# A change to a kernel

A Trainium2 kernel in raw Bass for eight cores. Each change is traced through the code before it is run; then its result is given, and at the end why.

## The inputs

From the reference program:

~~~python
kernel_name = 'mk_seq_postln_d1_jaxref_1024_752de4'
def setup_inputs(seed: int = 0):
    np.random.seed(seed)
    _w = jnp.asarray
    def _L0_attn_setup():
        import jax, jax.numpy as jnp
        import numpy as np
        D_MODEL = 1024
        B, S = (4, 4096)
        def _linear_scan(x_scan, a):
            def combine(l, r):
                al, xl = l
                ar, xr = r
                return (al * ar, ar * xl + xr)
            _, h = jax.lax.associative_scan(combine, (a, x_scan), axis=1)
            return h
        key = jax.random.key(seed)
        ks = jax.random.split(key, 4)
        scale = 1.0 / np.sqrt(D_MODEL)
        return {'x': jax.random.normal(ks[0], (B, S, D_MODEL), dtype=jnp.float32), 'Wg': jax.random.normal(ks[1], (D_MODEL, D_MODEL), dtype=jnp.float32) * scale, 'bg': jnp.zeros((D_MODEL,), dtype=jnp.float32), 'Wv': jax.random.normal(ks[2], (D_MODEL, D_MODEL), dtype=jnp.float32) * scale, 'bv': jnp.zeros((D_MODEL,), dtype=jnp.float32), 'Wd': jax.random.normal(ks[3], (D_MODEL, D_MODEL), dtype=jnp.float32) * scale, 'bd': jnp.ones((D_MODEL,), dtype=jnp.float32)}
    _L0_attn_in = _L0_attn_setup()
    def _L0_ffn_setup():
        import jax, jax.numpy as jnp
        import numpy as np
        DIM = 1024
        def _reference_tuple_inner(x, W_r, W_k, W_v, mu_r, mu_k):
            B, T, C = x.shape
            x_prev = jnp.concatenate([jnp.zeros((B, 1, C), x.dtype), x[:, :-1, :]], axis=1)
            xr = mu_r * x + (1.0 - mu_r) * x_prev
            xk = mu_k * x + (1.0 - mu_k) * x_prev
            r = jax.nn.sigmoid(jnp.einsum('btc,dc->btd', xr, W_r))
            k = jnp.einsum('btc,dc->btd', xk, W_k)
            k_act = jnp.square(jax.nn.relu(k))
            out = r * jnp.einsum('btc,dc->btd', k_act, W_v)
            new_state = x[:, -1, :]
            return (out, new_state)
        key = jax.random.key(seed)
        ks = jax.random.split(key, 6)
        B, T, C = (8, 2048, DIM)
        x = jax.random.normal(ks[0], (B, T, C), dtype=jnp.float32)
        s = 1.0 / np.sqrt(C)
        W_r = jax.random.uniform(ks[1], (C, C), jnp.float32, -s, s)
        W_k = jax.random.uniform(ks[2], (C, C), jnp.float32, -s, s)
        W_v = jax.random.uniform(ks[3], (C, C), jnp.float32, -s, s)
        mu_r = jax.random.uniform(ks[4], (C,), jnp.float32)
        mu_k = jax.random.uniform(ks[5], (C,), jnp.float32)
        return {'x': x, 'W_r': W_r, 'W_k': W_k, 'W_v': W_v, 'mu_r': mu_r, 'mu_k': mu_k}
    _L0_ffn_in = _L0_ffn_setup()
    _d = {
        "L0_attn_x": _L0_attn_in["x"],
        "L0_attn_Wg": _L0_attn_in["Wg"],
        "L0_attn_bg": _L0_attn_in["bg"],
        "L0_attn_Wv": _L0_attn_in["Wv"],
        "L0_attn_bv": _L0_attn_in["bv"],
        "L0_attn_Wd": _L0_attn_in["Wd"],
        "L0_attn_bd": _L0_attn_in["bd"],
        "L0_ffn_W_r": _L0_ffn_in["W_r"],
        "L0_ffn_W_k": _L0_ffn_in["W_k"],
        "L0_ffn_W_v": _L0_ffn_in["W_v"],
        "L0_ffn_mu_r": _L0_ffn_in["mu_r"],
        "L0_ffn_mu_k": _L0_ffn_in["mu_k"],
    }
    _x0 = _d["L0_attn_x"]
    _d["L0_attn_x"] = jax.random.normal(jax.random.fold_in(jax.random.key(seed), 1), (8, 4096, 1024), dtype=_x0.dtype)
    del _x0
    return _d
~~~

## The kernel

This version passes the check below. Parts that the changes do not touch are left out, as marked.

~~~python
import contextlib
import numpy as np
import concourse.bass as bass
import concourse.mybir as mybir
from concourse.bass_utils import run_bass_kernel_spmd
F32 = mybir.dt.float32
BF16 = mybir.dt.bfloat16
AF = mybir.ActivationFunctionType
ALU = mybir.AluOpType
D = 1024
NB = 8
T = 8
N = 512
SEQ = T * N
EPS = 1e-5
LAST = T - 1
H = N // 2
UNITS = [(t, k) for t in range(T) for k in range(NB)]
UIDX = {tk: u for u, tk in enumerate(UNITS)}
NU = len(UNITS)
NSLOT = NU + NB * T
END = NSLOT
STAT_AT = {t: 8 * t + 11 for t in range(T)}
STAT_AT.update({T + t: NU + 8 * t + (11 if t < T - 2 else 10) for t in range(T - 1)})
Q_STATS = {s: q for q, s in STAT_AT.items()}
Q_FIRST = {s + 1: q for q, s in STAT_AT.items()}
Q_SECOND = {s + 2: q for q, s in STAT_AT.items()}
Q_THIRD = {s + 3: q for q, s in STAT_AT.items()}
Q_FOURTH = {s + 4: q for q, s in STAT_AT.items()}
SUM_AT = {}
SQ_AT = {}
ADD1_AT = {}
ADD2_AT = {}
ADD3_AT = {}
for t in range(T):
    at = STAT_AT[t]
    free = STAT_AT[t - 1] + 1 if t else 0
    squares = (at - 8, at - 6, at - 3, at - 3)
    for k in range(4):
        SUM_AT.setdefault(max(free, UIDX[(t, 4 + k)] + 1), []).append((t, k))
        SQ_AT.setdefault(squares[k], []).append((t, k))
        if t < LAST:
            SUM_AT.setdefault(NU + 8 * t + 8, []).append((T + t, k))
            SQ_AT.setdefault(NU + 8 * t + (7, 8, 9, 9)[k], []).append((T + t, k))
    ADD1_AT[at - 3] = t
    ADD2_AT[at - 2] = t
    ADD3_AT[at - 1] = t
    if t < LAST:
        ADD1_AT[NU + 8 * t + 8] = T + t
        ADD2_AT[STAT_AT[T + t] - 1] = T + t
        ADD3_AT[STAT_AT[T + t] - 1] = T + t
MIX_AT = {}
for t in range(1, T):
    for k in range(NB):
        at = (2, 2, 3, 3, 4, 4, 5, 5) if t == 1 else (1, 2, 2, 3, 3, 4, 5, 5)
        MIX_AT.setdefault(NU + 8 * (t - 1) + at[k], []).append((t, k))
W_AT = {20 + 3 * i: (i // 4, i % 4) for i in range(12)}
ZUSE = {t: (t % 2, t // 2 + 1) for t in range(T)}
def build_nc():
    nc = bass.Bass("TRN2", target_bir_lowering=False)
    xt = nc.dram_tensor("xt", [T, 2, 128, 4 * N], F32, kind="ExternalInput").ap()
    wg_d = nc.dram_tensor("wg", [NB, 128, 1024], F32, kind="ExternalInput").ap()
    wv_d = nc.dram_tensor("wv", [NB, 128, 1024], F32, kind="ExternalInput").ap()
    wd_d = nc.dram_tensor("wd", [NB, 128, 1024], F32, kind="ExternalInput").ap()
    wr_d = nc.dram_tensor("wr", [NB, 128, 1024], F32, kind="ExternalInput").ap()
    wk_d = nc.dram_tensor("wk", [NB, 128, 1024], F32, kind="ExternalInput").ap()
    wo_d = nc.dram_tensor("wvf", [NB, 128, 1024], F32, kind="ExternalInput").ap()
    bpk_d = nc.dram_tensor("bpk", [128, 40], F32, kind="ExternalInput").ap()
    yt = nc.dram_tensor("yt", [T, 128, NB * N], F32, kind="ExternalOutput").ap()
    y1d = nc.dram_tensor("y1d", [128, NB * SEQ], F32, kind="Internal").ap()
    y1d3 = y1d.rearrange("p (k n) -> p k n", k=NB)
    es = contextlib.ExitStack()
    with es:
        def sb(name, shape, dt, stack=es):
            return stack.enter_context(nc.sbuf_tensor(name, shape, dt))
        wrb = sb("wrb", [128, 8192], BF16)
        wkb = sb("wkb", [128, 8192], BF16)
        wob = sb("wob", [128, 8192], BF16)
        z0 = sb("z0", [128, NB * (N + 1)], F32)
        z1 = sb("z1", [128, NB * (N + 1)], F32)
        xbf = [sb("xbf0", [128, NB * N], BF16), sb("xbf1", [128, NB * N], BF16)]
        xra = sb("xra", [128, NB * N], BF16)
        y1a = sb("y1a", [128, NB * (N + 1)], F32)
        muy = sb("muy", [128, 2 * N], F32)
        omu = sb("omu", [128, 16], F32)
        zs = sb("zs", [128, 4 * N], BF16)
# ... lines 87 to 90 left out
        bpk = sb("bpk_s", [128, 40], F32)
        ones = sb("ones", [128, 128], BF16)
# ... lines 93 to 95 left out
        wgb = sb("wgb", [128, 8192], BF16, part_a)
        wvb = sb("wvb", [128, 8192], BF16, part_a)
        wdb = sb("wdb", [128, 8192], BF16, part_a)
        xres = sb("xres", [128, 4 * N], F32, part_a)
        sg = sb("sg", [128, 2 * N], F32, part_a)
# ... lines 101 to 107 left out
        bank = [es.enter_context(nc.psum_tensor(f"b{i}", [128, N], F32)) for i in range(6)]
        psm = es.enter_context(nc.psum_tensor("psm", [128, N], F32))
        psq = es.enter_context(nc.psum_tensor("psq", [128, N], F32))
        def sem(name):
            return es.enter_context(nc.semaphore(name))
        s_const, s_bpk = sem("const"), sem("bpk_in")
        s_wa = [[sem(f"w{g}{k}_in") for g in "gvd"] for k in range(NB)]
        s_xf = [sem(f"xf{k}_in") for k in range(NB)]
        s_xc = sem("x0_cast")
        s_wr, s_wk, s_wo = sem("wr_in"), sem("wk_in"), sem("wo_in")
        s_xbf = [sem(f"xbf{i}_in") for i in range(3)]
        s_xres = [sem(f"xres{i}_in") for i in range(4)]
        s_st = [[sem(f"z{i}_out{h}") for h in range(2)] for i in range(2)]
        s_y1 = [sem(f"y1_{k}_in") for k in range(NB)]
        s_yo = [[sem(f"y{i}_out{h}") for h in range(2)] for i in range(2)]
        s_trio, s_grp, s_stat = sem("trio"), sem("grp"), sem("stat")
        s_sg, s_tv, s_sd = sem("sg_done"), sem("tv_done"), sem("sd_done")
        s_msq, s_rs, s_zq = sem("msq"), sem("rs"), sem("zq_done")
        s_rl, s_kab, s_r = sem("rl_done"), sem("kab_done"), sem("r_done")
        s_xs, s_scan, s_var, s_sub, s_app = sem("xs"), sem("scan"), sem("var_done"), sem("sub"), sem("app")
        s_myk, s_myr, s_xk, s_xr, s_om = sem("muy_k"), sem("muy_r"), sem("xk_mix"), sem("xr_mix"), sem("om")
        s_aff, s_car, s_z, s_zs, s_res = sem("aff"), sem("car"), sem("z_add"), sem("zs_done"), sem("res_add")
        s_rend, s_zsv, s_end_st, s_end_sq = sem("res_end"), sem("zs_end"), sem("end_stat"), sem("end_msq")
        s_end_var, s_end_ln, s_end_rs = sem("end_var"), sem("end_ln"), sem("end_rs")
        s_end_sub, s_end_app, s_end_out = sem("end_sub"), sem("end_app"), sem("end_out")
        s_omu, s_zero = sem("omu"), sem("y1_zero")
        s_add1, s_add2, s_add3, s_zqs = sem("sq_add1"), sem("sq_add2"), sem("sq_add3"), sem("zqs_done")
        block = es.enter_context(nc.Block())
        zqb = zq[:, :].bitcast(BF16)
        xf = y1a[:, 0:NB * N]
        y1buf = [y1a, z0]
        xk = [xra, xbf[1]]
        xr = [xbf[0], xrb]
        xin = [xbf[0], xbf[1], xra]
        def blk(t, k):
            return t[:, k * N:(k + 1) * N]
        def ring(t, i, n):
            return t[:, (i % n) * N:(i % n + 1) * N]
        def zcols(q, lo, hi):
            if q >= T:
                return rb[(q - T) % 2][:, lo * N:hi * N]
            return (z0, z1)[ZUSE[q][0]][:, lo * N:hi * N]
        def z3(q, h):
            return zcols(q, 4 * h, 4 * h + 4).rearrange("p (k n) -> p k n", k=4)
        def y1now(t, k):
            return y1buf[t % 2][:, k * (N + 1) + 1:(k + 1) * (N + 1)]
        def half1(k, h):
            first = k * (N + 1) + 1 + h * H
            return y1buf[LAST % 2][:, first:first + H]
        def y1prev(t, k):
            return y1buf[t % 2][:, k * (N + 1):k * (N + 1) + N]
        rend = rb[LAST % 2]
        endv = var
        pm = (psm, bank[(24 * LAST + 32) % 6])
        pq = (psq, bank[(24 * LAST + 33) % 6])
        def cols(h):
            return slice(h * H, (h + 1) * H)
        def half(t, k, h):
            return t[:, k * N + h * H:k * N + (h + 1) * H]
        def halves(t, k, n, h):
            return t[:, k * N:(k + n) * N].rearrange("p (k n) -> p k n", k=n)[:, :, h * H:(h + 1) * H]
        def over4(t):
            return bass.AP(t, 0, [[N, 128], [0, 4], [1, H]])
        mean4 = bass.AP(psm, 0, [[N, 128], [0, 4], [1, N]])
        rstd4 = bass.AP(psq, 0, [[N, 128], [0, 4], [1, N]])
        def wt(w, k, kc):
            return w[:, (k * 8 + kc) * 128:(k * 8 + kc + 1) * 128]
        @block.sync
        def _(sp):
            for k in range(NB):
                sp.dma_start(out=blk(xf, k), in_=xt[0, k // 4][:, (k % 4) * N:(k % 4 + 1) * N]).then_inc(s_xf[k], 16)
            sp.dma_start(out=bpk[:, :], in_=bpk_d).then_inc(s_bpk, 16)
            def load_res(u):
                t, k = UNITS[u]
                sp.wait_ge(s_z, u - 3 if u >= 12 else u - 7)
                sp.dma_start(out=ring(xres, u, 4), in_=xt[t, k // 4][:, (k % 4) * N:(k % 4 + 1) * N]).then_inc(s_xres[u % 4], 16)
            def load_y1(t, k):
                b, n = ZUSE[t]
                sp.wait_ge(s_st[b][k // 4], 16 * n)
                if t == 0:
                    sp.wait_ge(s_zero, 1)
                    sp.dma_start(out=y1now(0, k), in_=y1d3[:, k, 0:N]).then_inc(s_y1[k], 16)
                    return
                b, n = ZUSE[t - 1]
                sp.wait_ge(s_st[b][k // 4], 16 * n)
                if t == 1:
                    sp.wait_ge(s_st[0][0], 16 * ZUSE[6][1])
                    sp.wait_ge(s_st[0][1], 16 * ZUSE[6][1])
                else:
                    sp.wait_ge(s_res, 8 * (t - 2) + k + 1)
                sp.dma_start(out=y1buf[t % 2][:, k * (N + 1):(k + 1) * (N + 1)],
                             in_=y1d3[:, k, t * N - 1:(t + 1) * N]).then_inc(s_y1[k], 16)
            def store(q, h):
                sp.wait_ge(s_app, 2 * q + h + 1)
                if q < T:
                    sp.dma_start(out=y1d3[:, 4 * h:4 * h + 4, q * N:(q + 1) * N],
                                 in_=z3(q, h)).then_inc(s_st[ZUSE[q][0]][h], 16)
                else:
                    sp.dma_start(out=yt[q - T][:, 4 * h * N:(4 * h + 4) * N],
                                 in_=zcols(q, 4 * h, 4 * h + 4)).then_inc(s_yo[(q - T) % 2][h], 16)
            for s in range(END):
                if 8 <= s + 3 < NU:
                    load_res(s + 3)
                if s in Q_THIRD:
                    store(Q_THIRD[s], 0)
                if s in Q_FOURTH:
                    store(Q_FOURTH[s], 1)
                if s == 44:
                    for k in range(NB):
                        load_y1(0, k)
                if s == NU - 1:
                    for k in range(NB):
                        load_y1(1, k)
                if s >= NU + 7:
                    t, j = (s - NU - 7) // 8 + 2, (s - NU - 7) % 8
                    if t < T and j < 3:
                        for k in ((0, 1), (2, 3, 4), (5, 6, 7))[j]:
                            load_y1(t, k)
            yl = yt[LAST].rearrange("p (k n) -> p k n", k=NB)
            for h in range(2):
                for j in range(2):
                    sp.wait_ge(s_end_app, 2 * h + j + 1)
                    sp.dma_start(out=yl[:, 4 * j:4 * j + 4, cols(h)],
                                 in_=halves(rend, 4 * j, 4, h)).then_inc(s_end_out, 16)
            for i in range(2):
                for h in range(2):
                    sp.wait_ge(s_yo[i][h], 16 * (T // 2 - i))
            sp.wait_ge(s_end_out, 64)
        @block.gpsimd
        def _(g):
            def load_x(t, h):
                if t >= 3:
                    last = UIDX[(t - 3, NB - 1)]
                    g.wait_ge(s_trio, 3 * last + 3)
                g.dma_start(out=xin[t % 3][:, 4 * h * N:(4 * h + 4) * N], in_=xt[t, h]).then_inc(s_xbf[t % 3], 16)
            def load_wa(k):
                cols = slice(k * 1024, (k + 1) * 1024)
                g.dma_start(out=wgb[:, cols], in_=wg_d[k]).then_inc(s_wa[k][0], 16)
                g.dma_start(out=wvb[:, cols], in_=wv_d[k]).then_inc(s_wa[k][1], 16)
                g.dma_start(out=wdb[:, cols], in_=wd_d[k]).then_inc(s_wa[k][2], 16)
            load_wa(0)
            g.wait_ge(s_xf[4], 16)
            for k in range(1, 4):
                load_wa(k)
            def affine(u):
                g.wait_ge(s_sd, u + 1)
                g.tensor_scalar(out=ring(aa, u, 2), in0=ring(aa, u, 2), scalar1=0.998, scalar2=0.001,
                                op0=ALU.mult, op1=ALU.add).then_inc(s_aff, 1)
            def z_add(u):
                t, k = UNITS[u]
                g.wait_ge(s_scan, u + 1)
                zb = zcols(t, k, k + 1)
                g.tensor_copy(out=carry[:, k:k + 1], in_=zb[:, N - 1:N]).then_inc(s_car, 1)
                g.wait_ge(s_car, u + 1)
                if t == 0:
                    residual = blk(xf, k)
                else:
                    g.wait_ge(s_xres[u % 4], 16 * (u // 4 - 1))
                    residual = ring(xres, u, 4)
                g.tensor_tensor(out=zb, in0=zb, in1=residual, op=ALU.add).then_inc(s_z, 1)
            def pair_sum(q, k):
                if q < T:
                    g.wait_ge(s_z, UIDX[(q, 4 + k)] + 1)
                else:
                    g.wait_ge(s_res, 8 * (q - T) + 4 + k + 1)
                if q >= 1:
                    g.wait_ge(s_stat, q)
                g.tensor_tensor(out=blk(zs, k), in0=zcols(q, k, k + 1), in1=zcols(q, 4 + k, 5 + k),
                                op=ALU.add).then_inc(s_zs, 1)
            def res_add(t, k):
                g.wait_ge(s_om, 8 * t + k + 1)
                zb = blk(rb[t % 2], k)
                g.tensor_tensor(out=zb, in0=zb, in1=y1now(t, k), op=ALU.add).then_inc(s_res, 1)
            for s in range(END):
# ... lines 282 to 285 left out
                if NU < s <= NSLOT:
                    t, j = (s - 1 - NU) // 8, (s - 1 - NU) % 8
                    for i in range(3 * j, 3 * j + 3):
                        if i >= 16 and t < LAST:
                            res_add(t, i - 16)
                for q, k in SUM_AT.get(s, ()):
                    pair_sum(q, k)
                if s in (0, 1, 3, 4):
                    load_wa({0: 4, 1: 5, 3: 6, 4: 7}[s])
                if s in (2, 6, 9, 17, 25, 33, 41):
                    t = {2: 1, 6: 2, 9: 3, 17: 4, 25: 5, 33: 6, 41: 7}[s]
                    load_x(t, 0)
                    load_x(t, 1)
                if s == 12:
                    g.wait_ge(s_z, 8)
                    g.memset(bass.AP(y1a, 0, [[NB * (N + 1), 128], [N + 1, NB]]), 0.0).then_inc(s_zero, 1)
                if s in W_AT:
                    of, c = W_AT[s]
                    cols_c = slice(c * 2048, (c + 1) * 2048)
                    if of == 0:
                        g.dma_start(out=wrb[:, cols_c].rearrange("p (k n) -> p k n", k=2), in_=wr_d[2 * c:2 * c + 2].rearrange("k p n -> p k n")).then_inc(s_wr, 16)
                    elif of == 1:
                        g.dma_start(out=wob[:, cols_c].rearrange("p (k n) -> p k n", k=2), in_=wo_d[2 * c:2 * c + 2].rearrange("k p n -> p k n")).then_inc(s_wo, 16)
                    else:
                        g.dma_start(out=wkb[:, cols_c].rearrange("p (k n) -> p k n", k=2), in_=wk_d[2 * c:2 * c + 2].rearrange("k p n -> p k n")).then_inc(s_wk, 16)
            def res_half(j):
                h, k = j // 8, j % 8
                g.wait_ge(s_om, 8 * LAST + j + 1)
                zb = half(rend, k, h)
                g.tensor_tensor(out=zb, in0=zb, in1=half1(k, h), op=ALU.add).then_inc(s_res, 1)
            def pair_half(h, k):
                g.wait_ge(s_res, 8 * LAST + 8 * h + 4 + k + 1)
                g.tensor_tensor(out=half(zs, k, h), in0=half(rend, k, h), in1=half(rend, 4 + k, h),
                                op=ALU.add).then_inc(s_zs, 1)
            for h in range(2):
                for k in range(NB - h):
                    res_half(8 * h + k)
                    if h == 1 and 4 <= k < 6:
                        pair_half(h, k - 4)
        @block.scalar
        def _(a):
            a.wait_ge(s_bpk, 16)
            a.wait_ge(s_const, 4)
            def evac(u):
                t, k = UNITS[u]
                b = 3 * (u % 2)
                if u >= 2:
                    a.wait_ge(s_scan, u - 1)
                a.wait_ge(s_trio, 3 * u + 1)
                a.activation(out=ring(sg, u, 2), in_=bank[b][:, :], func=AF.Sigmoid,
                             bias=bpk[:, k:k + 1]).then_inc(s_sg, 1)
                a.wait_ge(s_trio, 3 * u + 2)
                a.activation(out=bank[b + 1][:, :], in_=bank[b + 1][:, :], func=AF.Tanh,
                             bias=bpk[:, 8 + k:9 + k]).then_inc(s_tv, 1)
                a.wait_ge(s_trio, 3 * u + 3)
                a.activation(out=ring(aa, u, 2), in_=bank[b + 2][:, :], func=AF.Sigmoid,
                             bias=bpk[:, 16 + k:17 + k]).then_inc(s_sd, 1)
            def square(q, p):
                if q < T:
                    a.wait_ge(s_z, UIDX[(q, 2 * p + 1)] + 1)
                else:
                    a.wait_ge(s_res, 8 * (q - T) + 2 * p + 2)
                if p >= 2:
                    a.wait_ge(s_add1, q + 1)
                elif q >= 1:
                    a.wait_ge(s_zqs, q)
                a.activation(out=zq[:, (p % 2) * 2 * N:(p % 2 + 1) * 2 * N], in_=zcols(q, 2 * p, 2 * p + 2),
                             func=AF.Square).then_inc(s_zq, 1)
            def square_mean(q):
                a.wait_ge(s_stat, q + 1)
                a.activation(out=var[:, :], in_=psm[:, :], func=AF.Square).then_inc(s_msq, 1)
            def rstd(q):
                a.wait_ge(s_var, q + 1)
                a.activation(out=var[:, :], in_=var[:, :], func=AF.Ln, bias=eps[:, 0:1]).then_inc(s_msq, 1)
                a.wait_ge(s_msq, 2 * q + 2)
                a.activation(out=psq[:, :], in_=var[:, :], func=AF.Exp, scale=-0.5).then_inc(s_rs, 1)
            def relu(n):
                t, k = n // 8, n % 8
                gidx = 24 * t + k
                a.wait_ge(s_grp, gidx + 1)
                if n >= 2:
                    a.wait_ge(s_kab, n - 1)
                else:
                    a.wait_ge(s_scan, NU)
                a.activation(out=ring(rl, n, 2), in_=bank[gidx % 6][:, :], func=AF.Relu).then_inc(s_rl, 1)
            def relu_square(n):
                t, k = n // 8, n % 8
                a.wait_ge(s_rl, n + 1)
                if t >= 2:
                    a.wait_ge(s_grp, 24 * (t - 2) + 24)
                a.activation(out=blk(kab[t % 2], k), in_=ring(rl, n, 2), func=AF.Square).then_inc(s_kab, 1)
            def gate(n):
                t, k = n // 8, n % 8
                gidx = 24 * t + 8 + k
                a.wait_ge(s_grp, gidx + 1)
                if t >= 2:
                    a.wait_ge(s_yo[t % 2][k // 4], 16 * (t // 2))
                a.activation(out=blk(rb[t % 2], k), in_=bank[gidx % 6][:, :], func=AF.Sigmoid).then_inc(s_r, 1)
            def muy_k(t, k):
                a.wait_ge(s_y1[k], 16 * (t + 1))
                if t == 1 and k < 2:
                    a.wait_ge(s_xr, 8)
                elif 8 * t + k >= 2:
                    a.wait_ge(s_xk, 8 * t + k - 1)
                a.activation(out=ring(muy, k, 2), in_=y1now(t, k), func=AF.Copy,
                             scale=bpk[:, 32 + k:33 + k]).then_inc(s_myk, 1)
            def muy_r(t, k):
                a.wait_ge(s_y1[k], 16 * (t + 1))
                if t == 0 and k < 2:
                    a.wait_ge(s_xk, 8)
                elif t == 1 and k < 2:
                    a.wait_ge(s_scan, NU)
                else:
                    a.wait_ge(s_xr, 8 * t + k - 1)
                a.activation(out=ring(muy2 if t else muy, k, 2), in_=y1now(t, k), func=AF.Copy,
                             scale=bpk[:, 24 + k:25 + k]).then_inc(s_myr, 1)
            for s in range(END):
                if s in Q_FIRST:
# ... lines 404 to 428 left out
            def square_half(h, k, n, added, count):
                a.wait_ge(added, count)
                if h == 0 and k == 0:
                    a.wait_ge(s_stat, 2 * T - 1)
                a.activation(out=halves(zqb, k, n, h), in_=halves(rend, k, n, h), func=AF.Square).then_inc(s_zq, 1)
            def statistics(h):
                a.wait_ge(s_end_st, h + 1)
                a.activation(out=endv[:, cols(h)], in_=pm[h][:, 0:H], func=AF.Square).then_inc(s_end_sq, 1)
                a.wait_ge(s_end_var, h + 1)
                a.activation(out=endv[:, cols(h)], in_=endv[:, cols(h)], func=AF.Ln,
                             bias=eps[:, 0:1]).then_inc(s_end_ln, 1)
                a.wait_ge(s_end_ln, h + 1)
                a.activation(out=pq[h][:, 0:H], in_=endv[:, cols(h)], func=AF.Exp,
                             scale=-0.5).then_inc(s_end_rs, 1)
# ... lines 443 to 450 left out
        @block.vector
        def _(v):
            v.memset(ones[:, :], 1.0 / D).then_inc(s_const, 1)
            v.memset(zs[:, 0:N], 0.0).then_inc(s_const, 1)
            v.memset(carry[:, :], 0.0).then_inc(s_const, 1)
            v.memset(eps[:, :], EPS).then_inc(s_const, 1)
            for k in range(NB):
                v.wait_ge(s_xf[k], 16)
                v.tensor_copy(out=blk(xbf[0], k), in_=blk(xf, k)).then_inc(s_xc, 1)
            v.wait_ge(s_bpk, 16)
            v.wait_ge(s_const, 4)
            v.tensor_scalar(out=omu[:, :], in0=bpk[:, 24:40], scalar1=-1.0, scalar2=1.0,
                            op0=ALU.mult, op1=ALU.add).then_inc(s_omu, 1)
            v.wait_ge(s_omu, 1)
            def product(u):
                b = 3 * (u % 2)
                v.wait_ge(s_sg, u + 1)
                v.wait_ge(s_tv, u + 1)
                v.tensor_tensor(out=ring(sg, u, 2), in0=ring(sg, u, 2), in1=bank[b + 1][:, :],
                                op=ALU.mult).then_inc(s_xs, 1)
            def scan(u):
                t, k = UNITS[u]
                v.wait_ge(s_aff, u + 1)
                v.wait_ge(s_xs, u + 1)
                if t >= 1:
                    v.wait_ge(s_car, UIDX[(t - 1, k)] + 1)
                b, n = ZUSE[t]
                if n >= 2:
                    v.wait_ge(s_st[b][k // 4], 16 * (n - 1))
                v.tensor_tensor_scan(out=zcols(t, k, k + 1), data0=ring(aa, u, 2), data1=ring(sg, u, 2),
                                     initial=carry[:, k:k + 1], op0=ALU.mult, op1=ALU.add).then_inc(s_scan, 1)
            def variance(q):
                v.wait_ge(s_msq, 2 * q + 1)
                v.tensor_tensor(out=var[:, :], in0=psq[:, :], in1=var[:, :],
                                op=ALU.subtract).then_inc(s_var, 1)
            def centre(q, h):
                v.wait_ge(s_zs, 4 * q + 4)
                v.wait_ge(s_zq, 4 * q + 4)
                v.tensor_tensor(out=z3(q, h), in0=z3(q, h), in1=mean4, op=ALU.subtract).then_inc(s_sub, 1)
            def scale(q, h):
                v.wait_ge(s_rs, q + 1)
                v.wait_ge(s_sub, 2 * q + h + 1)
                v.tensor_tensor(out=z3(q, h), in0=z3(q, h), in1=rstd4, op=ALU.mult).then_inc(s_app, 1)
            def add_first(q):
                v.wait_ge(s_zq, 4 * q + 2)
                v.tensor_tensor(out=acc[:, :], in0=zq[:, 0:2 * N], in1=zq[:, 2 * N:4 * N],
                                op=ALU.add).then_inc(s_add1, 1)
            def add_second(q):
                v.wait_ge(s_zq, 4 * q + 4)
                v.tensor_tensor(out=zq[:, 0:2 * N], in0=zq[:, 0:2 * N], in1=zq[:, 2 * N:4 * N],
                                op=ALU.add).then_inc(s_add2, 1)
            def add_third(q):
                v.wait_ge(s_add2, q + 1)
                v.tensor_tensor(out=acc[:, :], in0=acc[:, :], in1=zq[:, 0:2 * N], op=ALU.add).then_inc(s_add3, 1)
                v.wait_ge(s_add3, q + 1)
                if q >= 1:
                    v.wait_ge(s_stat, q)
                v.tensor_tensor(out=zqs[:, :], in0=acc[:, 0:N], in1=acc[:, N:2 * N],
                                op=ALU.add).then_inc(s_zqs, 1)
            def mix_k(t, k):
                v.wait_ge(s_myk, 8 * t + k + 1)
                if t == 0:
                    v.wait_ge(s_zero, 1)
                if t < 2:
                    v.wait_ge(s_trio, 3 * UIDX[((5, 7)[t], NB - 1)] + 3)
                else:
                    v.wait_ge(s_grp, 24 * (t - 2) + 8)
                v.scalar_tensor_tensor(out=blk(xk[t % 2], k), in0=y1prev(t, k), scalar=omu[:, 8 + k:9 + k],
                                       in1=ring(muy, k, 2), op0=ALU.mult, op1=ALU.add).then_inc(s_xk, 1)
            def mix_r(t, k):
                v.wait_ge(s_myr, 8 * t + k + 1)
                if t == 0:
                    v.wait_ge(s_trio, 3 * UIDX[(6, NB - 1)] + 3)
                elif t == 1:
                    v.wait_ge(s_z, NU)
                else:
                    v.wait_ge(s_grp, 24 * (t - 2) + 16)
                v.scalar_tensor_tensor(out=blk(xr[t % 2], k), in0=y1prev(t, k), scalar=omu[:, k:k + 1],
                                       in1=ring(muy2 if t else muy, k, 2), op0=ALU.mult,
                                       op1=ALU.add).then_inc(s_xr, 1)
            def gated(t, k):
                gidx = 24 * t + 16 + k
                v.wait_ge(s_r, 8 * t + k + 1)
                v.wait_ge(s_grp, gidx + 1)
                zb = blk(rb[t % 2], k)
                v.tensor_tensor(out=zb, in0=zb, in1=bank[gidx % 6][:, :], op=ALU.mult).then_inc(s_om, 1)
            for s in range(END):
                if s in ADD1_AT and s < NU + 8:
                    add_first(ADD1_AT[s])
                if s in ADD2_AT and s < NU + 8:
                    add_second(ADD2_AT[s])
                if s in ADD3_AT and s < NU + 8:
                    add_third(ADD3_AT[s])
                if s in Q_FIRST:
                    variance(Q_FIRST[s])
                if s < NU:
                    product(s)
                    scan(s)
                elif s < NSLOT:
                    t, j = (s - NU) // 8, (s - NU) % 8
                    for i in range(3 * j, 3 * j + 3):
                        if i >= 16 and t < LAST:
                            gated(t, i - 16)
                if s in Q_FIRST:
# ... lines 555 to 574 left out
            def gated_half(j):
                h, k = j // 8, j % 8
                v.wait_ge(s_r, 8 * LAST + k + 1)
                v.wait_ge(s_grp, 24 * LAST + 16 + j + 1)
                zb = half(rend, k, h)
                v.tensor_tensor(out=zb, in0=zb, in1=bank[(24 * LAST + 16 + j) % 6][:, 0:H],
                                op=ALU.mult).then_inc(s_om, 1)
            def variance_half(h):
                v.wait_ge(s_end_sq, h + 1)
                v.tensor_tensor(out=endv[:, cols(h)], in0=pq[h][:, 0:H], in1=endv[:, cols(h)],
                                op=ALU.subtract).then_inc(s_end_var, 1)
            def centre_half(h, j):
                zb = halves(rend, 4 * j, 4, h)
                v.tensor_tensor(out=zb, in0=zb, in1=over4(pm[h]), op=ALU.subtract).then_inc(s_end_sub, 1)
            def scale_half(h, j):
                v.wait_ge(s_end_rs, h + 1)
                v.wait_ge(s_end_sub, 2 * h + j + 1)
                zb = halves(rend, 4 * j, 4, h)
                v.tensor_tensor(out=zb, in0=zb, in1=over4(pq[h]), op=ALU.mult).then_inc(s_end_app, 1)
            def pair_first(k):
                v.wait_ge(s_res, 8 * LAST + 4 + k + 1)
                if k == 0:
                    v.wait_ge(s_stat, 2 * T - 1)
                v.tensor_tensor(out=half(zs, k, 0), in0=half(rend, k, 0), in1=half(rend, 4 + k, 0),
                                op=ALU.add).then_inc(s_zsv, 1)
# ... lines 600 to 617 left out
            v.wait_ge(s_res, 8 * LAST + 15)
            v.tensor_tensor(out=half(zs, 2, 1), in0=half(rend, 2, 1), in1=half(rend, 6, 1),
                            op=ALU.add).then_inc(s_zsv, 1)
            v.wait_ge(s_rend, 1)
            v.tensor_tensor(out=half(zs, 3, 1), in0=half(rend, 3, 1), in1=half(rend, 7, 1),
                            op=ALU.add).then_inc(s_zsv, 1)
            scale_half(0, 1)
            variance_half(1)
            centre_half(1, 0)
            centre_half(1, 1)
            scale_half(1, 0)
            scale_half(1, 1)
        @block.tensor
        def _(p):
            p.wait_ge(s_const, 4)
            for _ in range(36):
                p.matmul(out=psm[:, :], lhsT=ones[:, :], rhs=zs[:, 0:N], start=True, stop=True)
            def trio(u):
                t, k = UNITS[u]
                b = 3 * (u % 2)
                if u == 0:
                    for kc in range(NB):
                        p.wait_ge(s_xc, kc + 1)
                        for gi, w in enumerate((wgb, wvb, wdb)):
                            if kc == 0:
                                p.wait_ge(s_wa[0][gi], 16)
                            mm = p.matmul(out=bank[gi][:, :], lhsT=wt(w, 0, kc), rhs=blk(xin[0], kc),
                                          start=(kc == 0), stop=(kc == NB - 1))
                            if kc == NB - 1:
                                mm.then_inc(s_trio, 1)
                    return
                if t >= 1 and k == 0:
                    p.wait_ge(s_xbf[t % 3], 32 * (t // 3 + (t % 3 != 0)))
                for gi, (w, freed) in enumerate(((wgb, s_sg), (wvb, s_xs), (wdb, s_sd))):
                    if t == 0:
                        p.wait_ge(s_wa[k][gi], 16)
                    if u >= 2:
                        p.wait_ge(freed, u - 1)
                    for kc in range(NB):
                        mm = p.matmul(out=bank[b + gi][:, :], lhsT=wt(w, k, kc), rhs=blk(xin[t % 3], kc),
                                      start=(kc == 0), stop=(kc == NB - 1))
                    mm.then_inc(s_trio, 1)
            def group(t, i):
                gidx = 24 * t + i
                kind, k = i // 8, i % 8
                old = gidx - 6
                if old < 0:
                    u = NU - 2 + gidx // 3
                    p.wait_ge((s_sg, s_xs, s_sd)[gidx % 3], u + 1)
                else:
                    p.wait_ge((s_rl, s_r, s_om)[old % 24 // 8], 8 * (old // 24) + old % 8 + 1)
                w = (wkb, wrb, wob)[kind]
# ... lines 670 to 672 left out
                for kc in range(NB):
                    if kind == 0 and k == 0:
                        p.wait_ge(s_xk, 8 * t + kc + 1)
                    if kind == 1 and k == 0:
                        p.wait_ge(s_xr, 8 * t + kc + 1)
                    if kind == 2 and k == 0:
                        p.wait_ge(s_kab, 8 * t + kc + 1)
                    mm = p.matmul(out=bank[gidx % 6][:, :], lhsT=wt(w, k, kc), rhs=blk(rhs, kc),
                                  start=(kc == 0), stop=(kc == NB - 1))
                mm.then_inc(s_grp, 1)
            def stats(q):
                if q >= 1:
                    p.wait_ge(s_app, 2 * q)
                for k in range(4):
                    p.wait_ge(s_zs, 4 * q + k + 1)
                    p.matmul(out=psm[:, :], lhsT=ones[:, :], rhs=blk(zs, k), start=(k == 0), stop=(k == 3))
                p.wait_ge(s_zqs, q + 1)
                p.matmul(out=psq[:, :], lhsT=ones[:, :], rhs=zqs[:, :], start=True, stop=True).then_inc(s_stat, 1)
            for s in range(END):
                if s < NU:
# ... lines 693 to 700 left out
            def out_half(j):
# ... lines 702 to 707 left out
                for kc in range(NB):
                    if j == 0:
                        p.wait_ge(s_kab, 8 * LAST + kc + 1)
                    mm = p.matmul(out=bank[gidx % 6][:, 0:H], lhsT=wt(wob, k, kc), rhs=half(kab[LAST % 2], kc, h),
                                  start=(kc == 0), stop=(kc == NB - 1))
                mm.then_inc(s_grp, 1)
            def stat_half(h):
                if h == 0:
# ... lines 716 to 732 left out
                for k in range(NB - 2 * h, NB):
                    p.wait_ge(s_zq, sums + 4 + k - 2)
                    mm = p.matmul(out=pq[h][:, 0:H], lhsT=ones[:, :], rhs=half(zqb, k, h), start=False,
                                  stop=(k == NB - 1))
                mm.then_inc(s_end_st, 1)
            for j in range(11):
                out_half(j)
# ... lines 740 to 744 left out
def slab_lin(w):
    return np.ascontiguousarray(
        np.asarray(w, np.float32).reshape(8, 128, 8, 128)
        .transpose(2, 1, 0, 3).reshape(NB, 128, 1024))
def kernel(L0_attn_x, L0_attn_Wg, L0_attn_bg, L0_attn_Wv, L0_attn_bv, L0_attn_Wd,
           L0_attn_bd, L0_ffn_W_r, L0_ffn_W_k, L0_ffn_W_v, L0_ffn_mu_r, L0_ffn_mu_k):
    x = np.asarray(L0_attn_x, dtype=np.float32)
    B = x.shape[0]
    packs = [np.asarray(a, np.float32).reshape(NB, 128).T
             for a in (L0_attn_bg, L0_attn_bv, L0_attn_bd, L0_ffn_mu_r, L0_ffn_mu_k)]
    bpk = np.ascontiguousarray(np.concatenate(packs, axis=1))
# ... lines 756 to 777 left out
~~~

## The check

Each version is built for the chip and then run in the instruction-level simulator with its race detector on. The run must end, and the outputs must be finite and agree with the reference within bounds. A version can fail by a data race, a semaphore race, a deadlock, NaN or inf, wrong values, a read of memory that it has not written, or a refusal by the build. The simulator fills memory that was never written with NaN and refuses most reads of bytes that still belong to an earlier tile. The race detector takes semaphore waits and drains, with what follows from them, as order. Queue order serves between TensorE's matmuls and transposes, except in the row-tile case below; on another engine it does not order a compute instruction's write after an earlier compute instruction's read, whatever the distance. It also counts as data races, when nothing orders them, two engines on one PSUM bank and 32-partition quadrant, reads included; two matmuls from different row tiles of one tiling mode into one bank and quadrant; and two Pool instructions in which different Q7 cores both read or both write the same 16 partitions, the cores being counted from each operand's start partition. A wait on an engine's compute instruction covers its earlier compute instructions. Most reads of SBUF or PSUM bytes last written under another tensor's name are refused, padding included.

## Change 1, to the kernel above

~~~diff
--- before.py
+++ after.py
@@ -15,12 +15,15 @@
 EPS = 1e-5
 LAST = T - 1
 H = N // 2
-UNITS = [(t, k) for t in range(T) for k in range(NB)]
+UNITS = [(0, 0), (0, 1), (1, 0), (1, 1), (0, 2), (1, 2), (0, 3), (0, 4), (0, 5), (0, 6), (0, 7),
+         (1, 3), (1, 4), (1, 5), (1, 6), (1, 7)]
+UNITS += [(t, k) for t in range(2, T) for k in range(NB)]
 UIDX = {tk: u for u, tk in enumerate(UNITS)}
 NU = len(UNITS)
 NSLOT = NU + NB * T
 END = NSLOT
-STAT_AT = {t: 8 * t + 11 for t in range(T)}
+STAT_AT = {0: 14, 1: 20}
+STAT_AT.update({t: 8 * t + 11 for t in range(2, T)})
 STAT_AT.update({T + t: NU + 8 * t + (11 if t < T - 2 else 10) for t in range(T - 1)})
 Q_STATS = {s: q for q, s in STAT_AT.items()}
 Q_FIRST = {s + 1: q for q, s in STAT_AT.items()}
@@ -35,7 +38,7 @@
 for t in range(T):
     at = STAT_AT[t]
     free = STAT_AT[t - 1] + 1 if t else 0
-    squares = (at - 8, at - 6, at - 3, at - 3)
+    squares = (at - 6, at - 5, at - 3, at - 3) if t == 1 else (at - 8, at - 6, at - 3, at - 3)
     for k in range(4):
         SUM_AT.setdefault(max(free, UIDX[(t, 4 + k)] + 1), []).append((t, k))
         SQ_AT.setdefault(squares[k], []).append((t, k))
@@ -55,7 +58,7 @@
         at = (2, 2, 3, 3, 4, 4, 5, 5) if t == 1 else (1, 2, 2, 3, 3, 4, 5, 5)
         MIX_AT.setdefault(NU + 8 * (t - 1) + at[k], []).append((t, k))
 W_AT = {20 + 3 * i: (i // 4, i % 4) for i in range(12)}
-ZUSE = {t: (t % 2, t // 2 + 1) for t in range(T)}
+ZUSE = {0: (0, 1), 1: (1, 1), 2: (2, 1), 3: (0, 2), 4: (1, 2), 5: (0, 3), 6: (1, 3), 7: (0, 4)}
 def build_nc():
     nc = bass.Bass("TRN2", target_bir_lowering=False)
     xt = nc.dram_tensor("xt", [T, 2, 128, 4 * N], F32, kind="ExternalInput").ap()
@@ -111,13 +114,15 @@
         def sem(name):
             return es.enter_context(nc.semaphore(name))
         s_const, s_bpk = sem("const"), sem("bpk_in")
-        s_wa = [[sem(f"w{g}{k}_in") for g in "gvd"] for k in range(NB)]
-        s_xf = [sem(f"xf{k}_in") for k in range(NB)]
-        s_xc = sem("x0_cast")
+        s_wa = {k: [sem(f"w{g}{k}_in") for g in "gvd"] for k in range(2, NB)}
+        s_xf = [[sem(f"xf{t}_{k}_in") for k in range(NB)] for t in range(2)]
+        s_wf = [[sem(f"wf{h}_{g}_in") for g in "gvd"] for h in range(2)]
+        s_wf1 = [sem(f"wone_{g}_in") for g in "gvd"]
+        s_xc, s_wc = [sem("x0_cast"), sem("x1_cast")], sem("w_cast")
         s_wr, s_wk, s_wo = sem("wr_in"), sem("wk_in"), sem("wo_in")
         s_xbf = [sem(f"xbf{i}_in") for i in range(3)]
         s_xres = [sem(f"xres{i}_in") for i in range(4)]
-        s_st = [[sem(f"z{i}_out{h}") for h in range(2)] for i in range(2)]
+        s_st = [[sem(f"z{i}_out{h}") for h in range(2)] for i in range(3)]
         s_y1 = [sem(f"y1_{k}_in") for k in range(NB)]
         s_yo = [[sem(f"y{i}_out{h}") for h in range(2)] for i in range(2)]
         s_trio, s_grp, s_stat = sem("trio"), sem("grp"), sem("stat")
@@ -134,8 +139,10 @@
         s_add1, s_add2, s_add3, s_zqs = sem("sq_add1"), sem("sq_add2"), sem("sq_add3"), sem("zqs_done")
         block = es.enter_context(nc.Block())
         zqb = zq[:, :].bitcast(BF16)
-        xf = y1a[:, 0:NB * N]
-        y1buf = [y1a, z0]
+        xf = [y1a[:, 0:NB * N], wrb[:, :].bitcast(F32)]
+        wf = wob[:, :].bitcast(F32)
+        wf1 = wkb[:, :].bitcast(F32)
+        y1buf = [y1a, z1]
         xk = [xra, xbf[1]]
         xr = [xbf[0], xrb]
         xin = [xbf[0], xbf[1], xra]
@@ -146,7 +153,7 @@
         def zcols(q, lo, hi):
             if q >= T:
                 return rb[(q - T) % 2][:, lo * N:hi * N]
-            return (z0, z1)[ZUSE[q][0]][:, lo * N:hi * N]
+            return (z0, z1, y1a)[ZUSE[q][0]][:, lo * N:hi * N]
         def z3(q, h):
             return zcols(q, 4 * h, 4 * h + 4).rearrange("p (k n) -> p k n", k=4)
         def y1now(t, k):
@@ -174,12 +181,16 @@
             return w[:, (k * 8 + kc) * 128:(k * 8 + kc + 1) * 128]
         @block.sync
         def _(sp):
-            for k in range(NB):
-                sp.dma_start(out=blk(xf, k), in_=xt[0, k // 4][:, (k % 4) * N:(k % 4 + 1) * N]).then_inc(s_xf[k], 16)
-            sp.dma_start(out=bpk[:, :], in_=bpk_d).then_inc(s_bpk, 16)
+            def load_first(t):
+                for k in range(NB):
+                    sp.dma_start(out=blk(xf[t], k),
+                                 in_=xt[t, k // 4][:, (k % 4) * N:(k % 4 + 1) * N]).then_inc(s_xf[t][k], 16)
+            load_first(0)
+            sp.wait_ge(s_wf1[1], 16)
+            load_first(1)
             def load_res(u):
                 t, k = UNITS[u]
-                sp.wait_ge(s_z, u - 3 if u >= 12 else u - 7)
+                sp.wait_ge(s_z, u - 3 if u >= 20 else u - 7)
                 sp.dma_start(out=ring(xres, u, 4), in_=xt[t, k // 4][:, (k % 4) * N:(k % 4 + 1) * N]).then_inc(s_xres[u % 4], 16)
             def load_y1(t, k):
                 b, n = ZUSE[t]
@@ -191,8 +202,8 @@
                 b, n = ZUSE[t - 1]
                 sp.wait_ge(s_st[b][k // 4], 16 * n)
                 if t == 1:
-                    sp.wait_ge(s_st[0][0], 16 * ZUSE[6][1])
-                    sp.wait_ge(s_st[0][1], 16 * ZUSE[6][1])
+                    sp.wait_ge(s_st[1][0], 16 * ZUSE[6][1])
+                    sp.wait_ge(s_st[1][1], 16 * ZUSE[6][1])
                 else:
                     sp.wait_ge(s_res, 8 * (t - 2) + k + 1)
                 sp.dma_start(out=y1buf[t % 2][:, k * (N + 1):(k + 1) * (N + 1)],
@@ -206,7 +217,7 @@
                     sp.dma_start(out=yt[q - T][:, 4 * h * N:(4 * h + 4) * N],
                                  in_=zcols(q, 4 * h, 4 * h + 4)).then_inc(s_yo[(q - T) % 2][h], 16)
             for s in range(END):
-                if 8 <= s + 3 < NU:
+                if 16 <= s + 3 < NU:
                     load_res(s + 3)
                 if s in Q_THIRD:
                     store(Q_THIRD[s], 0)
@@ -245,10 +256,9 @@
                 g.dma_start(out=wgb[:, cols], in_=wg_d[k]).then_inc(s_wa[k][0], 16)
                 g.dma_start(out=wvb[:, cols], in_=wv_d[k]).then_inc(s_wa[k][1], 16)
                 g.dma_start(out=wdb[:, cols], in_=wd_d[k]).then_inc(s_wa[k][2], 16)
-            load_wa(0)
-            g.wait_ge(s_xf[4], 16)
-            for k in range(1, 4):
-                load_wa(k)
+            g.wait_ge(s_xf[1][4], 16)
+            load_wa(2)
+            load_wa(3)
             def affine(u):
                 g.wait_ge(s_sd, u + 1)
                 g.tensor_scalar(out=ring(aa, u, 2), in0=ring(aa, u, 2), scalar1=0.998, scalar2=0.001,
@@ -259,10 +269,10 @@
                 zb = zcols(t, k, k + 1)
                 g.tensor_copy(out=carry[:, k:k + 1], in_=zb[:, N - 1:N]).then_inc(s_car, 1)
                 g.wait_ge(s_car, u + 1)
-                if t == 0:
-                    residual = blk(xf, k)
-                else:
-                    g.wait_ge(s_xres[u % 4], 16 * (u // 4 - 1))
+                if t < 2:
+                    residual = blk(xf[t], k)
+                else:
+                    g.wait_ge(s_xres[u % 4], 16 * (u // 4 - 3))
                     residual = ring(xres, u, 4)
                 g.tensor_tensor(out=zb, in0=zb, in1=residual, op=ALU.add).then_inc(s_z, 1)
             def pair_sum(q, k):
@@ -290,23 +300,30 @@
                             res_add(t, i - 16)
                 for q, k in SUM_AT.get(s, ()):
                     pair_sum(q, k)
-                if s in (0, 1, 3, 4):
-                    load_wa({0: 4, 1: 5, 3: 6, 4: 7}[s])
-                if s in (2, 6, 9, 17, 25, 33, 41):
-                    t = {2: 1, 6: 2, 9: 3, 17: 4, 25: 5, 33: 6, 41: 7}[s]
+                if s < 4:
+                    load_wa(4 + s)
+                if s in (5, 12, 17, 25, 33, 41):
+                    t = {5: 2, 12: 3, 17: 4, 25: 5, 33: 6, 41: 7}[s]
                     load_x(t, 0)
                     load_x(t, 1)
-                if s == 12:
-                    g.wait_ge(s_z, 8)
+                if s == 40:
+                    g.wait_ge(s_st[2][0], 16)
+                    g.wait_ge(s_st[2][1], 16)
                     g.memset(bass.AP(y1a, 0, [[NB * (N + 1), 128], [N + 1, NB]]), 0.0).then_inc(s_zero, 1)
                 if s in W_AT:
                     of, c = W_AT[s]
                     cols_c = slice(c * 2048, (c + 1) * 2048)
                     if of == 0:
+                        if c == 0:
+                            g.wait_ge(s_z, UIDX[(1, NB - 1)] + 1)
                         g.dma_start(out=wrb[:, cols_c].rearrange("p (k n) -> p k n", k=2), in_=wr_d[2 * c:2 * c + 2].rearrange("k p n -> p k n")).then_inc(s_wr, 16)
                     elif of == 1:
+                        if c == 0:
+                            g.wait_ge(s_wc, 6)
                         g.dma_start(out=wob[:, cols_c].rearrange("p (k n) -> p k n", k=2), in_=wo_d[2 * c:2 * c + 2].rearrange("k p n -> p k n")).then_inc(s_wo, 16)
                     else:
+                        if c == 0:
+                            g.wait_ge(s_wc, 9)
                         g.dma_start(out=wkb[:, cols_c].rearrange("p (k n) -> p k n", k=2), in_=wk_d[2 * c:2 * c + 2].rearrange("k p n -> p k n")).then_inc(s_wk, 16)
             def res_half(j):
                 h, k = j // 8, j % 8
@@ -324,6 +341,13 @@
                         pair_half(h, k - 4)
         @block.scalar
         def _(a):
+            a.dma_start(out=bpk[:, :], in_=bpk_d).then_inc(s_bpk, 16)
+            for h in range(2):
+                for gi, w in enumerate((wg_d, wv_d, wd_d)):
+                    a.dma_start(out=blk(wf, 3 * h + gi), in_=w[0][:, h * N:(h + 1) * N]).then_inc(s_wf[h][gi], 16)
+            a.wait_ge(s_xf[0][5], 16)
+            for gi, w in enumerate((wg_d, wv_d, wd_d)):
+                a.dma_start(out=wf1[:, gi * 1024:(gi + 1) * 1024], in_=w[1]).then_inc(s_wf1[gi], 16)
             a.wait_ge(s_bpk, 16)
             a.wait_ge(s_const, 4)
             def evac(u):
@@ -454,9 +478,26 @@
             v.memset(zs[:, 0:N], 0.0).then_inc(s_const, 1)
             v.memset(carry[:, :], 0.0).then_inc(s_const, 1)
             v.memset(eps[:, :], EPS).then_inc(s_const, 1)
-            for k in range(NB):
-                v.wait_ge(s_xf[k], 16)
-                v.tensor_copy(out=blk(xbf[0], k), in_=blk(xf, k)).then_inc(s_xc, 1)
+            def cast_x(t, k):
+                v.wait_ge(s_xf[t][k], 16)
+                v.tensor_copy(out=blk(xbf[t], k), in_=blk(xf[t], k)).then_inc(s_xc[t], 1)
+            def cast_w(gi, h):
+                w = (wgb, wvb, wdb)[gi]
+                v.wait_ge(s_wf[h][gi], 16)
+                v.tensor_copy(out=w[:, h * N:(h + 1) * N], in_=blk(wf, 3 * h + gi)).then_inc(s_wc, 1)
+            def cast_w1(gi):
+                w = (wgb, wvb, wdb)[gi]
+                v.wait_ge(s_wf1[gi], 16)
+                v.tensor_copy(out=w[:, 1024:2048], in_=wf1[:, gi * 1024:(gi + 1) * 1024]).then_inc(s_wc, 1)
+            cast_x(0, 0)
+            for gi in range(3):
+                cast_w(gi, 0)
+            for k in range(1, 4):
+                cast_x(0, k)
+            for gi in range(3):
+                cast_w(gi, 1)
+            for k in range(4, NB):
+                cast_x(0, k)
             v.wait_ge(s_bpk, 16)
             v.wait_ge(s_const, 4)
             v.tensor_scalar(out=omu[:, :], in0=bpk[:, 24:40], scalar1=-1.0, scalar2=1.0,
@@ -477,6 +518,8 @@
                 b, n = ZUSE[t]
                 if n >= 2:
                     v.wait_ge(s_st[b][k // 4], 16 * (n - 1))
+                if t == 2 and k == 0:
+                    v.wait_ge(s_z, UIDX[(0, NB - 1)] + 1)
                 v.tensor_tensor_scan(out=zcols(t, k, k + 1), data0=ring(aa, u, 2), data1=ring(sg, u, 2),
                                      initial=carry[:, k:k + 1], op0=ALU.mult, op1=ALU.add).then_inc(s_scan, 1)
             def variance(q):
@@ -534,7 +577,20 @@
                 v.wait_ge(s_grp, gidx + 1)
                 zb = blk(rb[t % 2], k)
                 v.tensor_tensor(out=zb, in0=zb, in1=bank[gidx % 6][:, :], op=ALU.mult).then_inc(s_om, 1)
-            for s in range(END):
+            cast_w1(0)
+            product(0)
+            cast_w1(1)
+            cast_w1(2)
+            scan(0)
+            cast_x(1, 0)
+            cast_x(1, 1)
+            product(1)
+            cast_x(1, 2)
+            cast_x(1, 3)
+            scan(1)
+            for k in range(4, NB):
+                cast_x(1, k)
+            for s in range(2, END):
                 if s in ADD1_AT and s < NU + 8:
                     add_first(ADD1_AT[s])
                 if s in ADD2_AT and s < NU + 8:
@@ -630,26 +686,33 @@
         @block.tensor
         def _(p):
             p.wait_ge(s_const, 4)
-            for _ in range(36):
+            for _ in range(16):
                 p.matmul(out=psm[:, :], lhsT=ones[:, :], rhs=zs[:, 0:N], start=True, stop=True)
             def trio(u):
                 t, k = UNITS[u]
                 b = 3 * (u % 2)
-                if u == 0:
+                if k == 0 and t < 2:
                     for kc in range(NB):
-                        p.wait_ge(s_xc, kc + 1)
-                        for gi, w in enumerate((wgb, wvb, wdb)):
-                            if kc == 0:
-                                p.wait_ge(s_wa[0][gi], 16)
-                            mm = p.matmul(out=bank[gi][:, :], lhsT=wt(w, 0, kc), rhs=blk(xin[0], kc),
+                        p.wait_ge(s_xc[t], kc + 1)
+                        for gi, (w, freed) in enumerate(((wgb, s_sg), (wvb, s_xs), (wdb, s_sd))):
+                            if t == 0 and kc % 4 == 0:
+                                p.wait_ge(s_wc, 3 * (kc // 4) + gi + 1)
+                            if t == 1 and kc == 0:
+                                p.wait_ge(freed, u - 1)
+                            mm = p.matmul(out=bank[b + gi][:, :], lhsT=wt(w, 0, kc), rhs=blk(xin[t], kc),
                                           start=(kc == 0), stop=(kc == NB - 1))
                             if kc == NB - 1:
                                 mm.then_inc(s_trio, 1)
+                        if t == 0 and kc < 6:
+                            for _ in range(2):
+                                p.matmul(out=psm[:, :], lhsT=ones[:, :], rhs=zs[:, 0:N], start=True, stop=True)
                     return
-                if t >= 1 and k == 0:
-                    p.wait_ge(s_xbf[t % 3], 32 * (t // 3 + (t % 3 != 0)))
+                if t >= 2 and k == 0:
+                    p.wait_ge(s_xbf[t % 3], 32 * (t // 3 + (t % 3 == 2)))
                 for gi, (w, freed) in enumerate(((wgb, s_sg), (wvb, s_xs), (wdb, s_sd))):
-                    if t == 0:
+                    if t == 0 and k == 1:
+                        p.wait_ge(s_wc, 6 + gi + 1)
+                    elif t == 0:
                         p.wait_ge(s_wa[k][gi], 16)
                     if u >= 2:
                         p.wait_ge(freed, u - 1)
~~~

### Trace

1. The diff, in order.
- `UNITS` interleaves t=0 and t=1 in u0..u15. `STAT_AT` becomes 14 and 20 for q=0 and q=1, and the q=1 squares move.
- `ZUSE` adds a third buffer, index 2 = `y1a`, and `s_st` gains a third row.
- Semaphores: `s_wa` covers k=2..7. `s_xf` and `s_xc` are per t. `s_wf`, `s_wf1` and `s_wc` are new.
- Aliases: `xf[1]` in `wrb`, `wf` in `wob`, `wf1` in `wkb`, all as fp32. `y1buf[1]` becomes `z1`.
- sync: `load_first`, `load_res` bounds, `load_y1` waits.
- gpsimd: start-up, residuals, `load_x` slots, the `y1a` memset at s=40, three weight-load guards.
- scalar: ten start-up DMAs.
- vector: casts, unrolled units 0 and 1, one scan wait.
- tensor: 16 warm-ups, fillers into `psm`, `trio` branches.

2. Are the aliases in size and under one name? `wrb` has 8192 bf16 = 4096 fp32 = 8·512. `wf` uses blocks 0..5, 3072 fp32 of 4096. `wf1` uses 3·1024 = 3072. All are views of their own tensors, so the name is unchanged, and no SBUF tensor grows. `z0`, `z1` and `y1a` each have 4104 columns, so both `zcols` (4096) and 513-column y1 blocks fit. The DMAs from `a` and `sp` are fp32 to fp32, legal there because casting DMAs must come from GpSimd and these do not cast.

3. Does start-up lock? ACT issues bpk and six `wf` loads, waits for `s_xf[0][5]`, then issues `wf1`. SP issues x0, waits for `s_wf1[1]`, then issues x1. Pool waits for `s_xf[1][4]`. No edge returns. DVE casts x0 and six weight pieces, which is all `trio(0)` needs. `product(0)` then waits behind `cast_w1(0)`, whose input is a DMA. `scan(0)` and `scan(1)` need only trios 0 and 1. `trio(1)` needs `s_wc` 9, issued before `scan(0)`. `trio(2)` needs `s_xc[1]` 8, the last four issued after `scan(1)`, which does not need `trio(2)`. The chain is acyclic.

4. Do the weight counts name the right bytes? `wt(w,0,kc)` for kc=0..3 is columns 0..511, half h=0, with waits 1, 2, 3. For kc=4 the waits are 4, 5, 6, the h=1 copies in the same gi order. k=1 waits 7, 8, 9 for columns 1024..2047. Unit (1,1) is u3, behind u1 on TensorE. (1,2)=u5 follows (0,2)=u4, and (1,3)=u11 follows (0,3)=u6, so the t=0 waits cover the missing `s_wa` waits.

5. Are banks reused early by the new branch? u2 uses banks 0..2 and at kc=0 waits `s_sg`, `s_xs` and `s_sd` for 1, the consumers of unit 0. u0 needs none. The fillers write only `psm` and read `zs` block 0. `pair_sum(0,0)` overwrites that block after `s_z` 8, which descends from later TensorE work. `psm` has no reader before `stats(0)`.

6. Is carry right under the interleaving? u2 waits `s_car` 1, u3 waits 2, u5=(1,2) waits 5, u11=(1,3) waits 7, u15 waits 11. Each is `UIDX[(0,k)]+1`, and the Pool copy is counted by u. t=2 starts at u16 and waits 3 for k=0, as (1,0) is u2.

7. Can t=2 scans overwrite x0 in `y1a` while it is in use? Units (0,k) end at u10. `if t == 2 and k == 0` waits `s_z` 11, covering every residual read, and later scans follow that wait. DVE's own cast reads need more than queue order. They reach the scan through `s_xc`, the trio, the evacuation and `s_aff`.

8. Are the borrowed weight buffers released? `wrb` is read by DVE casts and by `z_add` up to u15. At s=20 the DMA waits `s_z` 16, which also descends from the casts through `trio(2)`. `wob` (s=32) waits `s_wc` 6, all six readers. `wkb` (s=44) waits 9.

9. Z buffers: z0 serves q 0, 3, 5, 7; z1 serves 1, 4, 6; `y1a` serves 2. `scan(3,·)` waits `s_st[0]` 16, `scan(4,·)` waits `s_st[1]` 16, `scan(5)` waits 32 on row 0, `scan(6)` waits 32 on row 1, `scan(7)` waits 48 on row 0. Each names the previous store of that half, and that wait keeps the stores serial, so no count mixes two in flight. `scan(5,0)` at 40 needs `store(3,0)` from slot 38. Between lie only `load_res(41)` and `load_res(42)`, needing `s_z` 38 and 39, so no cycle.

10. y1 loads: the memset at s=40 waits both halves of `s_st[2]`, stored at slots 30 and 31. SP at s=44 waits `s_zero`. `load_y1(1,k)` overwrites z1 after `s_st[1]` reaches 48, q=6's store, z1's last. It reads columns 511..1023, guarded by q=1 and q=0 stores. For t=3 the guards are row 0 at 32 and row 2 at 16. DMA order is therefore carried by semaphores, which the Trainium skill (DMA: Bandwidth & Descriptors) requires.

11. x inputs: `xra` takes t=2 at s=5, unused before. t=3 at s=12 waits `s_trio` 33 (u10). t=4 at s=17 waits 48 (u15). Counts: t=2 waits 32, t=3 32, t=4 32, t=5 64, t=6 64, t=7 64, matching first and second loads of each semaphore. `xres`: u16 waits 16·(4−3)=16. `load_res(20)` waits `s_z` 17, freeing slot 0 after u16.

12. Statistics, q=0: squares at 6, 8, 11, 11 need `s_z` 2, 7, 9, 11. Pair sums at 8..11 need 8..11. Adds are at 11, 12, 13 and stats at 14. q=1: squares at 14, 15, 17, 17 need 4, 12, 14, 16; the first two wait `s_zqs` 1 from DVE slot 13. Pair sums at 15, 15, 15, 16 wait `s_stat` 1 and `s_z` 13..16. Adds are at 17, 18, 19. Does `square(2,0)` at ACT slot 19 lock with `add_third(1)` at DVE slot 19? `add_third` heads that slot, before `product(19)`, and needs only slot 17 squares and `stats(0)`. It closes, and `s_zqs` 2 also protects `zq` and `acc`. `stats(1)` at 20 waits `s_app` 2, from slots after 15, and `pair_sum(2,0)` at 21 follows it.

13. DVE now starts its loop at s=2. The first add is slot 11 and the first `Q_FIRST` is 15, so the printed lines lose nothing. The Pool calls of `affine` and `z_add`, the ACT loop and DVE's centre and scale calls are left out.

14. Weighing: no fault was found. The riskiest new access is the t=2 scan into `y1a` over x0, closed by `v.wait_ge(s_z, UIDX[(0, NB - 1)] + 1)`. Next is z1 as the y1 buffer, closed by the `s_st[1]` waits for 48. The forecast is that the version passes, with residual doubt in the unseen loop bodies.

Verdict before the run: it passes the check (chance of passing: 88 in 100).

### Result

The version passed the check. It also gave the right result on a Trainium2 chip.

## Why change 1 passed

A near version deadlocked:

~~~text
DeadlockException: Deadlock detected!
simulate(): machine quiescent with 5 timeline(s) still parked — deadlock:
  Core 0: DVE waits for SP, SP waits for PL, PL waits for DVE.
  Core 0: DVE is stuck at I-3171 (EventSemaphore, just before kernel.py:520): z0_out0 (Sem158) is 0 and must be >= 16. SP I-74 (DMACopy, kernel.py:214) would add 16, but comes 3 instructions after I-71, where SP is stuck; 3 more instructions would add to it.
  Core 0: SP is stuck at I-71 (EventSemaphore, just before kernel.py:194): z_add (Sem198) is 16 and must be >= 17. PL I-641 (TensorTensor, kernel.py:277) would add 1, but comes 4 instructions after I-637, where PL is stuck; 47 more instructions would add to it.
[cut]
~~~

From that version to this one (the hunks that bear on the fault; 3 others are left out):

~~~diff
--- before.py
+++ after.py
@@ -59,5 +59,5 @@
         MIX_AT.setdefault(NU + 8 * (t - 1) + at[k], []).append((t, k))
 W_AT = {20 + 3 * i: (i // 4, i % 4) for i in range(12)}
-ZUSE = {t: (t % 2, t // 2 + 1) for t in range(T)}
+ZUSE = {0: (0, 1), 1: (1, 1), 2: (2, 1), 3: (0, 2), 4: (1, 2), 5: (0, 3), 6: (1, 3), 7: (0, 4)}
 def build_nc():
     nc = bass.Bass("TRN2", target_bir_lowering=False)
@@ -123,5 +123,5 @@
         s_xbf = [sem(f"xbf{i}_in") for i in range(3)]
         s_xres = [sem(f"xres{i}_in") for i in range(4)]
-        s_st = [[sem(f"z{i}_out{h}") for h in range(2)] for i in range(2)]
+        s_st = [[sem(f"z{i}_out{h}") for h in range(2)] for i in range(3)]
         s_y1 = [sem(f"y1_{k}_in") for k in range(NB)]
         s_yo = [[sem(f"y{i}_out{h}") for h in range(2)] for i in range(2)]
@@ -154,5 +154,5 @@
             if q >= T:
                 return rb[(q - T) % 2][:, lo * N:hi * N]
-            return (z0, z1)[ZUSE[q][0]][:, lo * N:hi * N]
+            return (z0, z1, y1a)[ZUSE[q][0]][:, lo * N:hi * N]
         def z3(q, h):
             return zcols(q, 4 * h, 4 * h + 4).rearrange("p (k n) -> p k n", k=4)
@@ -518,4 +519,6 @@
                 if n >= 2:
                     v.wait_ge(s_st[b][k // 4], 16 * (n - 1))
+                if t == 2 and k == 0:
+                    v.wait_ge(s_z, UIDX[(0, NB - 1)] + 1)
                 v.tensor_tensor_scan(out=zcols(t, k, k + 1), data0=ring(aa, u, 2), data1=ring(sg, u, 2),
                                      initial=carry[:, k:k + 1], op0=ALU.mult, op1=ALU.add).then_inc(s_scan, 1)
~~~

The deciding place is the first reuse of a z buffer. SP runs `load_res(s + 3)` before `store` in each slot. At slot 17, `load_res(20)` waits for `s_z` 17, and only then comes `store(0, 0)`, since `STAT_AT[0]` is 14.

In the near version `ZUSE[2]` was (0, 2), so `scan(16)` waited for `s_st[0][0]` 16. `z_add(16)`, the seventeenth `s_z` increment, waits for that scan, and the store sits behind the SP wait. This closes the ring in the message: DVE I-3171 sees z_out 0 of 16, SP I-71 sees z_add 16 of 17, and I-74 is three instructions later.

Now `ZUSE[2]` is (2, 1) and `zcols` selects `y1a`. With n = 1, `if n >= 2` adds no store wait, so unit 16 can finish. z0 is first reused by tile 3 at u24. SP reaches tile 0's two stores after `s_z` 17 and 18, which do not depend on u24.

The new buffer holds x0 until unit 10's residual is read. `v.wait_ge(s_z, UIDX[(0, NB - 1)] + 1)`, a wait for 11, guards it. What happens without that wait is not run. The deciding rule, a wait whose increment lies behind a wait on its own result, comes from the code and the message.

The trace in hindsight. Step 9 comes nearest the deciding point: it lists the new buffer order and tests `scan(5,0)` at 40 against `store(3,0)` at slot 38, where `load_res(41)` and `load_res(42)` need 38 and 39. It did not test tile 0's store behind `load_res(20)`, the ring the near run hit, so the role of the third buffer in avoiding a deadlock was never stated. Step 7 rightly closes the x0 overwrite with the wait for 11. Step 13 leaves the omitted loop bodies open; the pass settles those for the simulator, and the separate chip run gave the right result.

To carry over. When units are interleaved so that an early tile's statistics and store come later, check for each buffer reuse that the store it waits for is not queued behind a wait on the reusing unit itself, as `load_res(20)` was ahead of `store(0, 0)`.
